# A change to a kernel

A Trainium2 kernel in raw Bass. Each change is traced through the code before it is run; then its result is given, and at the end why.

## The inputs

From the reference program:

~~~python
kernel_name = 'mk_conv_attn_hybrid_d2_conv_nchw2048_r4_cdaf0f'
~~~

The reference program's inputs, by name, type and shape:

~~~text
x: float32 [8, 512, 16, 16]
L0_conv_cfc_w: float32 [512, 3]
L0_conv_bn_w: float32 [512]
L0_conv_bn_b: float32 [512]
L1_attn_w_q: float32 [512, 512]
L1_attn_w_k: float32 [512, 512]
L1_attn_w_v: float32 [512, 512]
L1_attn_w_o: float32 [512, 512]
L1_ffn_gate_w: float32 [8, 512]
L1_ffn_wg: float32 [8, 512, 256]
L1_ffn_wu: float32 [8, 512, 256]
L1_ffn_wd: float32 [8, 256, 512]
L1_ffn_sg: float32 [512, 512]
L1_ffn_su: float32 [512, 512]
L1_ffn_sd: float32 [512, 512]
~~~

## The kernel

This version passes the check below. Parts that the changes do not touch are left out, as marked.

~~~python
from contextlib import ExitStack
import numpy as np
import concourse.bass as bass
from concourse import mybir
B, C, S = 8, 512, 256
NH, D = 16, 32
E, I = 8, 256
IS = 512
P = 128
CB = C // P
TT = S // P
NT = B * TT
# ... lines 13 to 20 left out
NTILES = (2 * B * S + E * (P - 1)) // P
# ... lines 22 to 25 left out
fp32r = mybir.dt.float32r
fp16 = mybir.dt.float16
i32 = mybir.dt.int32
u32 = mybir.dt.uint32
# ... lines 30 to 51 stand in the diff
        self.base = 0
    def up(self):
        self.n += 1
        return self.value()
    def value(self):
        return self.n + self.base
    def enter(self, turn, per):
        self.start, self.per = self.n, per
        self.base = turn * per
    def leave(self, turns):
        assert self.n - self.start == self.per, (self.n - self.start, self.per)
        self.n += (turns - 1) * self.per
        self.base = 0
def layer_kernel(nc, x, params, wqkvo, gate, ws, wgu, wd, out):
    ctx = ExitStack()
    with ctx:
        def sb(name, shape, dt=fp32, scope=ctx):
            return scope.enter_context(nc.sbuf_tensor(name, shape, dt))
        x2_rows = nc.dram_tensor("x2_rows", [B * S, C], fp32, kind="Internal").ap()
        x2_cols = nc.dram_tensor("x2_cols", [B * P, CB * S], fp32, kind="Internal").ap()
# ... lines 72 to 74 left out
        ones = sb("ones", [P, P])
        before = sb("before", [P, P])
        iota_f = sb("iota_f", [P, P])
        token_f = sb("token_f", [P, 2 * NT])
        maxes = sb("maxes", [P, NT, 8])
        topi = sb("topi", [P, NT, 8])
        w12 = sb("w12", [P, 2, NT])
        slots = sb("slots", [P, 2 * NT], u32)
        ids = sb("ids", [P, NTILES], u32)
        tile_expert = sb("tile_expert", [1, NTILES], u32)
        a_scope = ExitStack()
        sw_h = sb("sw_h", [P, 3, CB * C], fp32r, a_scope)
        sw_l = sb("sw_l", [P, 3, CB * C], fp32r, a_scope)
# ... lines 88 to 94 stand in the diff
        kT = sb("kT", [P, CB, S], fp32, a_scope)
        v = sb("v", [P, TT, C], fp32, a_scope)
        probs = sb("probs", [P, 4, 2 * 384], fp32, a_scope)
        rden = sb("rden", [P, S], fp32, a_scope)
        att = sb("att", [P, S], fp32, a_scope)
# ... lines 100 to 105 stand in the diff
        idx8 = sb("idx8", [P, TT, 8], u32, a_scope)
        mean_var = sb("mean_var", [P, TT, 2], fp32, a_scope)
        bn6 = sb("bn6", [P, TT, 6], fp32, a_scope)
        var_eps = sb("var_eps", [P, TT], fp32, a_scope)
# ... lines 110 to 137 left out
        es = sb("es", [P, I])
        eh = sb("eh", [P, I])
        ehT = sb("ehT", [P, I])
        yo = sb("yo", [P, 3, C])
# ... lines 142 to 156 stand in the diff
        masked = sb("masked", [P, 2 * NT, E], fp32, b_scope)
        cmp = sb("cmp", [P, E, NT], fp32, b_scope)
        cmp8 = sb("cmp8", [P, 2, E, E], fp32, b_scope)
        s8 = sb("s8", [P, 4, E], fp32, b_scope)
        te = sb("te", [1, NTILES, E], fp32, b_scope)
        te_f = sb("te_f", [1, NTILES], fp32, b_scope)
        ex = sb("ex", [P, 4, NT], fp32, b_scope)
# ... lines 164 to 171 left out
        PS = [scores[:, i, :] for i in range(4)]
        PS += [ctx.enter_context(nc.psum_tensor(f"PS{i}", [P, 512], fp32))[:, :] for i in range(4, 8)]
        score_bank, od_bank, ring_bank = PS[0:4], PS[4], PS[5:8]
        gu_bank, dn_bank = PS[0:2], PS[2:4]
        route_bank, ids_bank = PS[4], PS[5]
# ... lines 177 to 185 left out
        dve_step, pool_step, act_step = sem("dve_step"), sem("pool_step"), sem("act_step")
# ... lines 187 to 194 left out
        var1_ready, rstd1_ready, var2_ready, rstd2_ready = (
            sem("var1_ready"), sem("rstd1_ready"), sem("var2_ready"), sem("rstd2_ready"))
        xn_ready, xt_h_done, x2_ready = sem("xn_ready"), sem("xt_h_done"), sem("x2_ready")
        ring_full = [sem(f"ring_full{k}") for k in range(RING)]
        ring_free = [sem(f"ring_free{k}") for k in range(RING)]
        scores_full, tanh_done, exp_done, mask_done = (
# ... lines 201 to 203 left out
        x2_stored, x2T_stored = sem("x2_stored"), sem("x2T_stored")
        attention_over = sem("attention_over")
        wgu_loaded, wd_loaded = sem("wgu_loaded"), sem("wd_loaded")
        xc_loaded, xb_h_done, xb_l_done = sem("xc_loaded"), sem("xb_h_done"), sem("xb_l_done")
        gu_full, silu_done, h_done, hh_done, hl_done = (
            sem("gu_full"), sem("silu_done"), sem("h_done"), sem("hh_done"), sem("hl_done"))
        dn_full, dn_free = sem("dn_full"), sem("dn_free")
        chosen_ready, prefix_full, gap_exp = (
            sem("chosen_ready"), sem("prefix_full"), sem("gap_exp"))
        onehot_ready, ids_full, ids_ready, experts_ready = (
            sem("onehot_ready"), sem("ids_full"), sem("ids_ready"), sem("experts_ready"))
# ... lines 215 to 225 left out
        def stand_alone(eng):
            eng.sem_inc(wait_carrier, 1)
        def tile_at(b, tt):
            return at(T, b)[:, tt * C:(tt + 1) * C]
        def filled(part, item, s):
            k, used = ring(part, item, s)
            return ring_full[k], used + 1
        def emptied(part, item, s):
            k, used = ring(part, item, s)
            return ring_free[k], used + 1
# ... lines 236 to 243 left out
        def _(sp):
# ... lines 245 to 247 left out
            for k in range(NW):
                if k >= 3:
                    sp.wait_ge(wlo_done, k - 2)
                sp.dma_start(stage[:, k % 3, :], chunk_of(k, wqkvo, ws)).then_inc(stage_loaded[k % 3], 16)
            def store_x2(b):
                sp.wait_ge(x2_ready, b + 1)
                sp.dma_start(x2_rows[bass.ds(b * S, S), :].rearrange("(t p) c -> p t c", p=P),
# ... lines 255 to 273 stand in the diff
                sp.wait_ge(xb_l_done, b)
                sp.dma_start(xc[:, :], x2_cols[bass.ds(b * P, P), :]).then_inc(xc_loaded, 16)
                sp.dma_start(at(wgu_sb, b), at(wgu, b)).then_inc(wgu_loaded, 16)
            sp.wait_ge(dn_full, B)
            for e in range(E):
                sp.dma_start(at(wd_sb, e), at(wd, e)).then_inc(wd_loaded, 16)
            with sp.Fori(0, NTILES // 3) as i:
                for k in range(3):
                    sp.wait_ge(yo_ready, 3 * i + k + 1)
                    sp.dma_start(y_slots[bass.ds((3 * i + k) * P, P), :], yo[:, k, :]).then_inc(yo_stored[k], 16)
            with sp.Fori(0, NT // 4) as i:
                for k in range(4):
                    sp.wait_ge(fin_ready, 4 * i + k + 1)
                    sp.dma_start(out[bass.ds((4 * i + k) * P, P), :], fin[:, k, 1, :]).then_inc(out_stored[k], 16)
            for k in range(4):
                sp.wait_ge(out_stored[k], 16 * (NT // 4))
        @block.gpsimd
        def _(pool):
# ... lines 292 to 297 left out
            ):
                pool.affine_select(out=t, in_=t, compare_op=op, fill=fill, base=base, pattern=pattern,
                                   channel_multiplier=mult).then_inc(consts_done, 1)
# ... lines 301 to 310 left out
            for k in range(NW):
                pool.wait_ge(whi_done, k + 1)
                pool.tensor_tensor(chunk_of(k, w_l, sw_l), stage[:, k % 3, :],
                                   chunk_of(k, w_h, sw_h).bitcast(fp32), ALU.subtract).then_inc(wlo_done, 1)
# ... lines 315 to 317 left out
            def rstd_of(var_ready, rstd_ready, b):
                pool.wait_ge(var_ready, b + 1)
                pool.tensor_tensor(rstd[:, :], var_eps[:, :], powers[:, 0:TT], ALU.pow).then_inc(rstd_ready, 1)
# ... lines 321 to 325 left out
                    ins = pool.affine_select(out=t, in_=t, compare_op=ALU.is_ge, fill=0.0, base=0,
                                             pattern=[[0, 2], [1, P]], channel_multiplier=-1)
                ins.then_inc(mask_done, 1)
            def att_low(b, c):
# ... lines 330 to 338 stand in the diff
                mask(b, 5)
                mask(b, 6)
                att_low(b, 1)
# ... lines 342 to 352 stand in the diff
                    pool.wait_ge(hh_done, CB * b + j + 1)
                    pool.tensor_tensor(hl[:, j, :], hf[:, j % 2, :], hh[:, j, :].bitcast(fp32),
                                       ALU.subtract).then_inc(hl_done, 1)
            with pool.Fori(0, B) as b:
                hidden_low_of(b)
            pool.wait_ge(ids_ready, 1)
            for t in range(NTILES):
                if t >= 3:
                    pool.wait_ge(xT_full, t - 2)
                pool.indirect_dma_start(xg[:, t % 3, :], None, x2_rows[:, :],
                                        bass.IndirectOffsetOnAxis(ids[:, t:t + 1], 0)).then_inc(xg_loaded[t % 3], 16)
            for k in range(3):
                pool.wait_ge(yo_stored[k], 16 * (NTILES // 3))
# ... lines 366 to 373 left out
        def _(act):
            act.dma_start(prm[:, :], params).then_inc(prm_loaded, 16)
            act.dma_start(gate_sb[:, :, :], gate).then_inc(gate_loaded, 16)
            for k in range(NW):
                act.wait_ge(stage_loaded[k % 3], 16 * (k // 3 + 1))
                act.activation(chunk_of(k, w_h, sw_h), stage[:, k % 3, :], ACT.Copy).then_inc(whi_done, 1)
            act.wait_ge(z_ready, 1)
            act.activation(small[:, 15, :], small[:, 14, :], ACT.Exp, scale=-1.0).then_inc(ez_ready, 1)
            def tokens(part, b, s):
                for tt in range(TT):
                    act.wait_ge(*filled(part, f"YT{tt}", s))
                    k, _ = ring(part, f"YT{tt}", s)
                    act.activation(tile_at(b, tt), ring_bank[k], ACT.Copy).then_inc(ring_free[k], 1)
            def xt_high(part, s):
                for h in range(2):
                    act.wait_ge(*filled(part, f"XN{h}", s))
                    k, _ = ring(part, f"XN{h}", s)
                    act.activation(xt_h[:, 2 * h:2 * h + 2, :].rearrange("p c s -> p (c s)"), ring_bank[k],
                                   ACT.Copy).then_inc(xt_h_done, 1)
            def values(part, s):
                for tt in range(TT):
                    act.wait_ge(*filled(part, f"V{tt}", s))
                    k, _ = ring(part, f"V{tt}", s)
                    act.activation(v[:, tt, :], ring_bank[k], ACT.Copy).then_inc(ring_free[k], 1)
            def soft(b, p, first=False):
                act.wait_ge(scores_full, 8 * b + p + 1)
                if not (first and p < 4):
                    act.wait_ge(pv_done, 4 * b + p // 2 - 1)
                act.activation(probs[:, p % 4, :].rearrange("p (h q) -> p h q", h=2),
                               scores[:, 2 * (p % 2):2 * (p % 2) + 2, 0:384], ACT.Tanh,
                               scale=1.0 / (np.sqrt(D) * SOFTCAP)).then_inc(tanh_done, 1)
                act.wait_ge(tanh_done, 8 * b + p + 1)
                act.activation(probs[:, p % 4, :], probs[:, p % 4, :], ACT.Exp, scale=SOFTCAP).then_inc(exp_done, 1)
            def att_high(b, c):
                act.wait_ge(att_ready, 4 * b + c + 1)
                act.activation(att_h[:, c, :], att[:, :], ACT.Copy).then_inc(att_h_done, 1)
            def x2_transposed(part, s):
                for h in range(2):
# ... lines 412 to 465 stand in the diff
            def gated(t):
                act.wait_ge(egu_full, t + 1)
                act.activation(es[:, :], egu_bank[:, 0:I], ACT.Silu).then_inc(esilu_done, 1)
            act.wait_ge(dn_full, B)
# ... lines 470 to 475 left out
        def _(dve):
            n = Steps()
            def fill(t, value):
                dve.memset(t, value).then_inc(fills_done, 1)
# ... lines 480 to 500 left out
            def step_of(ins):
                ins.then_inc(dve_step, 1)
                return n.up()
# ... lines 504 to 606 left out
            def affine(b):
                xb = at(T, b).rearrange("p (k s) -> p k s", k=CB)
                ab, bb = coefA[:, bass.ds(b * CB, CB)], coefB[:, bass.ds(b * CB, CB)]
                for k in range(CB):
                    ins = dve.tensor_scalar(front[:, k * S:(k + 1) * S], xb[:, k, :], ab[:, k:k + 1], bb[:, k:k + 1],
                                            ALU.mult, ALU.add)
                ins.then_inc(y_ready, 1)
# ... lines 614 to 628 left out
            def first_norm(part, b, s):
                for tt in range(TT):
                    dve.wait_ge(*emptied(part, f"YT{tt}", s))
                layernorm(front, b, var1_ready, rstd1_ready).then_inc(xn_ready, 1)
            def xt_low(part, b, s):
                for h in range(2):
                    dve.wait_ge(xt_h_done, 2 * b + h + 1)
                    k, _ = ring(part, f"XN{h}", s)
                    dve.tensor_tensor(xt_l[:, 2 * h:2 * h + 2, :].rearrange("p c s -> p (c s)"), ring_bank[k],
                                      xt_h[:, 2 * h:2 * h + 2, :].rearrange("p c s -> p (c s)").bitcast(fp32),
                                      ALU.subtract).then_inc(ring_free[k], 1)
            def project_out(part, item, s):
                dve.wait_ge(*filled(part, item, s))
                k, _ = ring(part, item, s)
                h = int(item[1])
                dst = (qT if item[0] == "Q" else kT)[:, 2 * h:2 * h + 2, :].rearrange("p c s -> p (c s)")
                dve.tensor_copy(dst, ring_bank[k]).then_inc(ring_free[k], 1)
            def normalise(b, c, first=False):
                dve.wait_ge(pv_done, 4 * b + c + 1)
                dve.wait_ge(dve_step, step_of(dve.reciprocal(rden[:, :], od_bank[:, S:2 * S])))
                if not first:
                    dve.wait_ge(att_l_done, 4 * b + c)
                dve.tensor_tensor(att[:, :], od_bank[:, 0:S], rden[:, :], ALU.mult).then_inc(att_ready, 1)
            def gate_top(part, b, s):
                dve.wait_ge(*filled(part, "GT", s))
                k, _ = ring(part, "GT", s)
                dve.tensor_copy(lg[:, :], ring_bank[k][:, 0:TT * E]).then_inc(ring_free[k], 1)
                dve.wait_ge(*emptied(part, "GT", s))
# ... lines 657 to 659 left out
                dve.wait_ge(dve_step, n.value())
# ... lines 661 to 663 left out
                dve.wait_ge(dve_step, n.value())
                step_of(dve.tensor_copy(maxes[:, bass.ds(b * TT, TT), :], top8[:, :, :]))
                dve.wait_ge(dve_step, step_of(dve.tensor_copy(topi[:, bass.ds(b * TT, TT), :], idx8[:, :, :])))
            def second(part, b, s, first=False):
                for tt in range(TT):
                    dve.wait_ge(*filled(part, f"OP{tt}", s))
                    k, _ = ring(part, f"OP{tt}", s)
                    dve.tensor_tensor(tile_at(b, tt), ring_bank[k], tile_at(b, tt),
                                      ALU.add).then_inc(ring_free[k], 1)
                for tt in range(TT):
                    dve.wait_ge(*emptied(part, f"OP{tt}", s))
# ... lines 675 to 732 stand in the diff
                for k, d in enumerate((1, 2, 4, 8)):
                    dst = R[k % 2]
                    step_of(dve.tensor_copy(dst[:, 0:d, :], src[:, 0:d, :]))
# ... lines 736 to 742 stand in the diff
                dve.wait_ge(dve_step, step_of(dve.tensor_tensor(
                    cmp[:, :, :], s8[:, 0, :].unsqueeze(2).to_broadcast([P, E, NT]),
                    iota_f[:, 0:NT].unsqueeze(1).to_broadcast([P, E, NT]), ALU.is_gt)))
                step_of(dve.tensor_reduce(s8[:, 1, :], cmp[:, :, :], AX.X, ALU.add))
                dve.wait_ge(dve_step, step_of(dve.tensor_tensor(
                    cmp8[:, 0, :, :], iota_f[:, 0:E].unsqueeze(1).to_broadcast([P, E, E]),
                    iota_f[:, 0:E].unsqueeze(2).to_broadcast([P, E, E]), ALU.is_lt)))
                dve.wait_ge(dve_step, step_of(dve.tensor_tensor(
# ... lines 751 to 756 stand in the diff
                    step_of(dve.tensor_tensor(masked[:, j * NT:(j + 1) * NT, :], picked[:, j, :, :], R[0], ALU.mult))
                dve.wait_ge(dve_step, n.value())
                dve.wait_ge(dve_step, step_of(dve.tensor_reduce(slot_f[:, 0, :], masked[:, :, :], AX.X, ALU.add)))
                step_of(dve.tensor_copy(slots[:, :], slot_f[:, 0, :]))
                dve.wait_ge(dve_step, step_of(dve.tensor_copy(slot_i[:, 0, :], slot_f[:, 0, :])))
                step_of(dve.tensor_scalar(slot_i[:, 1, :], slot_i[:, 0, :], 7, None, ALU.logical_shift_right))
# ... lines 763 to 801 stand in the diff
            def hidden_T(t):
                dve.wait_ge(hT_full, t + 1)
                dve.tensor_copy(ehT[:, :], hT_bank[:, 0:I]).then_inc(hT_ready, 1)
# ... lines 805 to 817 left out
            dve.wait_ge(dn_free, B)
# ... lines 819 to 838 left out
        def _(pe):
# ... lines 840 to 869 left out
            def y_transposes(part, b, s):
                pe.wait_ge(y_ready, b + 1)
                for tt in range(TT):
                    bank, full = begin(part, f"YT{tt}", s)
                    for k in range(CB):
                        ins = pe.transpose(bank[:, k * P:(k + 1) * P], front[:, k * S + tt * P:k * S + (tt + 1) * P],
                                           ident[:, :])
                    ins.then_inc(full, 1)
            def transposes(part, name, src, s):
                for h in range(2):
                    bank, full = begin(part, f"{name}{h}", s)
                    for k in range(2):
                        for tt in range(TT):
                            at_c = tt * C + (2 * h + k) * P
                            ins = pe.transpose(bank[:, k * S + tt * P:k * S + (tt + 1) * P], src[:, at_c:at_c + P],
                                               ident[:, :])
                    ins.then_inc(full, 1)
            def wslice(t, j, k, lo_, hi_):
                return t[:, j, k * C + lo_:k * C + hi_]
            def heads_projection(part, item, s):
                j = "QK".index(item[0])
                bank, full = begin(part, item, s)
                for m in range(2):
                    lo_ = (2 * int(item[1]) + m) * P
                    ins = triple(bank[:, m * S:(m + 1) * S], range(CB),
                                 lambda k, a: wslice((w_h, w_l)[a], j, k, lo_, lo_ + P),
                                 lambda k, a: (xt_h, xt_l)[a][:, k, :])
                ins.then_inc(full, 1)
            def values_projection(part, s, tt):
                bank, full = begin(part, f"V{tt}", s)
                triple(bank, range(CB), lambda k, a: (xt_h, xt_l)[a][:, k, tt * P:(tt + 1) * P],
                       lambda k, a: wslice((w_h, w_l)[a], 2, k, 0, C)).then_inc(full, 1)
            def head_scores(b, p, first):
                if not (first and p < 2):
                    pe.wait_ge(tanh_done, 8 * b + p - 1)
                for h in (2 * p, 2 * p + 1):
                    bank, c, r = score_bank[2 * (p % 2) + h % 2], h // HC, D * (h % HC)
                    pe.matmul(bank[:, 0:S], kT[r:r + D, c, 0:P], qT[r:r + D, c, :], start=True, stop=True)
                    ins = pe.matmul(bank[:, S:S + P], kT[r:r + D, c, P:S], qT[r:r + D, c, P:S], start=True, stop=True)
                ins.then_inc(scores_full, 1)
            def head_values(b, c, first):
# ... lines 911 to 922 left out
            def out_projection(part, b):
                pe.wait_ge(att_l_done, 4 * b + 4)
                for tt in range(TT):
# ... lines 926 to 934 stand in the diff
                for tt in range(TT):
                    for k in range(CB):
                        ins = pe.matmul(bank[:, tt * E:(tt + 1) * E], x2T[:, k * S + tt * P:k * S + (tt + 1) * P],
                                        gate_sb[:, k, :], start=k == 0, stop=k == CB - 1)
                ins.then_inc(full, 1)
# ... lines 940 to 1001 stand in the diff
                bank = gu_bank[j % 2]
                for g in range(2):
                    ins = triple(bank[:, g * S:(g + 1) * S], range(CB),
                                 lambda k, a: wslice((sw_h, sw_l)[a], g, k, j * P, (j + 1) * P),
                                 lambda k, a: (xb_h, xb_l)[a][:, k, :])
                ins.then_inc(gu_full, 1)
            def down_chunk(b, j, first):
                pe.wait_ge(hl_done, CB * b + j + 1)
                if j == 0 and not first:
                    pe.wait_ge(dn_free, b)
                for tt in range(TT):
                    for m, (a, c) in enumerate(((0, 0), (0, 1), (1, 0))):
                        ins = pe.matmul(dn_bank[tt], (hh, hl)[a][:, j, tt * P:(tt + 1) * P],
                                        wslice((sw_h, sw_l)[c], 2, j, 0, C), start=j == 0 and m == 0,
# ... lines 1016 to 1037 stand in the diff
                    ins = pe.transpose(xT_bank[:, c * P:(c + 1) * P], xg[:, k, c * P:(c + 1) * P], ident[:, :])
                ins.then_inc(xT_full, 1)
            def expert_hidden(t, e):
                pe.wait_ge(xT_ready, t + 1)
# ... lines 1042 to 1087 left out
def kernel(**inputs):
# ... lines 1089 to 1108 left out
    ins, args = {}, []
# ... lines 1110 to 1116 left out
    tokens = r.results[0]["out_tokens"]
    return np.ascontiguousarray(tokens.reshape(B, S, C).transpose(0, 2, 1)).reshape(B, C, 16, 16)
~~~

## The check

Each version is built for the chip and then run in the instruction-level simulator with its race detector on. The run must end, and the outputs must be finite and agree with the reference within bounds. A version can fail by a data race, a semaphore race, a deadlock, NaN or inf, wrong values, a read of memory that it has not written, or a refusal by the build. The simulator fills memory that was never written with NaN and refuses most reads of bytes that still belong to an earlier tile.

## Change 1, to the kernel above

~~~diff
--- before.py
+++ after.py
@@ -30,22 +30,26 @@
 ALU = mybir.AluOpType
 ACT = mybir.ActivationFunctionType
 AX = mybir.AxisListType
-FRONT_ONLY = ["YT0", "YT1", "XN0", "XN1", "Q0", "K0", "Q1", "K1", "V0", "V1"]
-STEP_FIRST = ["YT0", "YT1", "XN0", "XN1", "Q0", "K0", "Q1", "K1", "V0", "V1", "OP0", "OP1"]
-STEP_MID = ["YT0", "YT1", "X2T0", "X2T1", "GT", "XN0", "XN1", "Q0", "K0", "Q1", "K1", "V0", "V1", "OP0", "OP1"]
-STEP_LAST = ["X2T0", "X2T1", "GT", "OP0", "OP1"]
-TAIL = ["X2T0", "X2T1", "GT"]
 RING = 3
+STEP = ["XN0", "XN1", "X2T0", "X2T1", "GT", "Q0", "K0", "Q1", "K1", "V0", "V1", "YT0", "YT1", "OP0", "OP1"]
+GATE_ITEMS = ["X2T0", "X2T1", "GT"]
+PARTS = {
+    "lead": (1, ["YT0", "YT1"]),
+    "front": (1, [i for i in STEP[:13] if i not in GATE_ITEMS]),
+    "first": (1, [i for i in STEP if i not in GATE_ITEMS]),
+    "mid": (B - 3, STEP),
+    "late": (1, [i for i in STEP if i[:2] != "YT"]),
+    "last": (1, GATE_ITEMS + ["OP0", "OP1"]),
+    "tail": (1, GATE_ITEMS),
+}
 def ring(part, item, b):
-    order, first, per = {
-        "front": (FRONT_ONLY, 0, 0),
-        "first": (STEP_FIRST, len(FRONT_ONLY), 0),
-        "mid": (STEP_MID, len(FRONT_ONLY) + len(STEP_FIRST), len(STEP_MID) // RING),
-        "last": (STEP_LAST, len(FRONT_ONLY) + len(STEP_FIRST) + (B - 2) * len(STEP_MID), 0),
-        "tail": (TAIL, len(FRONT_ONLY) + len(STEP_FIRST) + (B - 2) * len(STEP_MID) + len(STEP_LAST), 0),
-    }[part]
-    n = first + order.index(item)
-    return n % RING, n // RING + ((b - 1) * per if per else 0)
+    n = 0
+    for name, (steps, items) in PARTS.items():
+        if name == part:
+            break
+        n += steps * len(items)
+    n += items.index(item)
+    return n % RING, n // RING + ((b - 1) * (len(items) // RING) if part == "mid" else 0)
 class Steps:
     def __init__(self):
         self.n = 0
@@ -88,7 +92,6 @@
         w_h = sb("w_h", [P, 4, CB * C], fp32r, a_scope)
         w_l = sb("w_l", [P, 4, CB * C], fp32r, a_scope)
         front = sb("front", [P, CB * S], fp32, a_scope)
-        x2 = sb("x2", [P, TT * C], fp32, a_scope)
         xt_h = sb("xt_h", [P, CB, S], fp32r, a_scope)
         xt_l = sb("xt_l", [P, CB, S], fp32r, a_scope)
         qT = sb("qT", [P, CB, S], fp32, a_scope)
@@ -100,6 +103,7 @@
         att_h = sb("att_h", [P, CB, S], fp32r, a_scope)
         att_l = sb("att_l", [P, CB, S], fp32r, a_scope)
         x2T = sb("x2T", [P, CB * S], fp32, a_scope)
+        x2 = sb("x2", [P, TT * C], fp32, a_scope)
         gate_sb = sb("gate_sb", [P, CB, E], fp32, a_scope)
         lg = sb("lg", [P, TT * E], fp32, a_scope)
         top8 = sb("top8", [P, TT, 8], fp32, a_scope)
@@ -142,15 +146,15 @@
         sw_words = 2 * 3 * CB * C
         sb("gap", [P, sw_words - (E * (I // P) * C + C + 3 * I + 3 * C)])
         wgu_sb = sb("wgu_sb", [P, E, CB * 2 * I])
-        xg = sb("xg", [P, 3, C])
         b_scope = ExitStack()
         xc = sb("xc", [P, CB * S], fp32, b_scope)
         xb_h = sb("xb_h", [P, CB, S], fp32r, b_scope)
         xb_l = sb("xb_l", [P, CB, S], fp32r, b_scope)
+        hh = sb("hh", [P, CB, S], fp32r, b_scope)
+        hl = sb("hl", [P, CB, S], fp32r, b_scope)
         sg = sb("sg", [P, 2, S], fp32, b_scope)
         hf = sb("hf", [P, 2, S], fp32, b_scope)
-        hh = sb("hh", [P, CB, S], fp32r, b_scope)
-        hl = sb("hl", [P, CB, S], fp32r, b_scope)
+        xg = sb("xg", [P, 3, C], fp32, b_scope)
         picked = sb("picked", [P, 2, NT, E], fp32, b_scope)
         chosen = sb("chosen", [P, NT, E], fp32, b_scope)
         r4 = sb("r4", [P, 4, NT, E], fp32, b_scope)
@@ -255,19 +259,23 @@
                              x2[:, :].rearrange("p (t c) -> p t c", t=TT)).then_inc(x2_stored, 16)
             def store_x2T(part, b, s):
                 sp.wait_ge(*emptied(part, "X2T0", s))
+                stand_alone(sp)
                 sp.wait_ge(*emptied(part, "X2T1", s))
                 sp.dma_start(x2_cols[bass.ds(b * P, P), :], x2T[:, :]).then_inc(x2T_stored, 16)
             store_x2(0)
-            with sp.Fori(1, B - 1) as b:
+            with sp.Fori(1, B - 2) as b:
                 store_x2T("mid", b - 1, b)
                 store_x2(b)
+            store_x2T("late", B - 3, B - 2)
+            store_x2(B - 2)
+            sp.wait_ge(*filled("late", "XN1", B - 2))
+            sp.wait_ge(x2T_stored, 16)
+            sp.dma_start(xc[:, :], x2_cols[0:P, :]).then_inc(xc_loaded, 16)
             store_x2T("last", B - 2, B - 1)
             store_x2(B - 1)
             store_x2T("tail", B - 1, B)
-            sp.wait_ge(attention_over, 1)
+            sp.wait_ge(gu_full, 1)
             sp.wait_ge(x2T_stored, 16 * B)
-            sp.wait_ge(x2_stored, 16 * B)
-            sp.dma_start(xc[:, :], x2_cols[0:P, :]).then_inc(xc_loaded, 16)
             sp.dma_start(at(wgu_sb, 0), at(wgu, 0)).then_inc(wgu_loaded, 16)
             with sp.Fori(1, B) as b:
                 sp.wait_ge(xc_loaded, 16 * b)
@@ -330,9 +338,7 @@
                 pool.wait_ge(att_h_done, 4 * b + c + 1)
                 pool.tensor_tensor(att_l[:, c, :], att[:, :], att_h[:, c, :].bitcast(fp32),
                                    ALU.subtract).then_inc(att_l_done, 1)
-            def step(b, has_front):
-                if has_front:
-                    rstd_of(var1_ready, rstd1_ready, b + 1)
+            def step(b, has_next):
                 for p in range(5):
                     mask(b, p)
                 att_low(b, 0)
@@ -342,11 +348,15 @@
                 mask(b, 7)
                 att_low(b, 2)
                 att_low(b, 3)
+                if has_next:
+                    rstd_of(var1_ready, rstd1_ready, b + 2)
                 rstd_of(var2_ready, rstd2_ready, b)
             rstd_of(var1_ready, rstd1_ready, 0)
+            rstd_of(var1_ready, rstd1_ready, 1)
             step(0, True)
-            with pool.Fori(1, B - 1) as b:
+            with pool.Fori(1, B - 2) as b:
                 step(b, True)
+            step(B - 2, False)
             step(B - 1, False)
             def hidden_low_of(b):
                 for j in range(CB):
@@ -412,54 +422,63 @@
                     act.wait_ge(*filled(part, f"X2T{h}", s))
                     k, _ = ring(part, f"X2T{h}", s)
                     act.activation(x2T[:, 512 * h:512 * (h + 1)], ring_bank[k], ACT.Copy).then_inc(ring_free[k], 1)
-            def step(part, b, has_front, has_back):
+            def step(part, b, has_front, has_back, has_next):
                 first = isinstance(b, int) and b == 0
                 soft(b, 0, first)
+                soft(b, 1, first)
                 if has_front:
-                    tokens(part, b + 1, b)
-                soft(b, 1, first)
+                    xt_high(part, b)
+                soft(b, 2, first)
+                soft(b, 3, first)
                 if has_back:
                     x2_transposed(part, b)
-                soft(b, 2, first)
-                soft(b, 3, first)
-                if has_front:
-                    xt_high(part, b)
                 soft(b, 4, first)
                 att_high(b, 0)
                 soft(b, 5, first)
+                att_high(b, 1)
                 soft(b, 6, first)
-                att_high(b, 1)
                 soft(b, 7, first)
                 att_high(b, 2)
                 att_high(b, 3)
                 if has_front:
                     values(part, b)
+                if has_next:
+                    tokens(part, b + 2, b)
                 if has_back:
                     act.wait_ge(x2T_stored, 16 * b)
-            tokens("front", 0, 0)
+            def split_high(b):
+                act.wait_ge(xc_loaded, 16 * (b + 1))
+                act.activation(xb_h[:, :, :].rearrange("p c s -> p (c s)"), xc[:, :], ACT.Copy).then_inc(xb_h_done, 1)
+            tokens("lead", 0, 0)
             xt_high("front", 0)
             values("front", 0)
+            tokens("front", 1, 0)
             act.wait_ge(wlo_done, NW)
-            step("first", 0, True, False)
-            with act.Fori(1, B - 1) as b:
-                step("mid", b, True, True)
-            step("last", B - 1, False, True)
+            step("first", 0, True, False, True)
+            with act.Fori(1, B - 2) as b:
+                step("mid", b, True, True, True)
+            step("late", B - 2, True, True, False)
+            split_high(0)
+            step("last", B - 1, False, True, False)
+            def gated_shared(b, j):
+                act.wait_ge(gu_full, CB * b + j + 1)
+                act.activation(sg[:, j % 2, :], gu_bank[j % 2][:, 0:S], ACT.Silu).then_inc(silu_done, 1)
+                act.wait_ge(h_done, CB * b + j + 1)
+                act.activation(hh[:, j, :], hf[:, j % 2, :], ACT.Copy).then_inc(hh_done, 1)
+            gated_shared(0, 0)
+            gated_shared(0, 1)
             x2_transposed("tail", B)
+            gated_shared(0, 2)
+            gated_shared(0, 3)
+            split_high(1)
             act.wait_ge(attention_over, 1)
             act.activation(ex[:, 1, :], ex[:, 0, :], ACT.Exp).then_inc(gap_exp, 1)
-            def shared(b, first=False):
-                act.wait_ge(xc_loaded, 16 * (b + 1))
-                if not first:
-                    act.wait_ge(gu_full, CB * b)
-                act.activation(xb_h[:, :, :].rearrange("p c s -> p (c s)"), xc[:, :], ACT.Copy).then_inc(xb_h_done, 1)
+            with act.Fori(1, B - 1) as b:
                 for j in range(CB):
-                    act.wait_ge(gu_full, CB * b + j + 1)
-                    act.activation(sg[:, j % 2, :], gu_bank[j % 2][:, 0:S], ACT.Silu).then_inc(silu_done, 1)
-                    act.wait_ge(h_done, CB * b + j + 1)
-                    act.activation(hh[:, j, :], hf[:, j % 2, :], ACT.Copy).then_inc(hh_done, 1)
-            shared(0, True)
-            with act.Fori(1, B) as b:
-                shared(b)
+                    gated_shared(b, j)
+                split_high(b + 1)
+            for j in range(CB):
+                gated_shared(B - 1, j)
             def x_transposed(t):
                 act.wait_ge(xT_full, t + 1)
                 act.activation(xgT[:, :], xT_bank, ACT.Copy).then_inc(xT_ready, 1)
@@ -675,58 +694,86 @@
                 if not first:
                     dve.wait_ge(x2_stored, 16 * b)
                 layernorm(x2, b, var2_ready, rstd2_ready).then_inc(x2_ready, 1)
-            def step(part, b, has_front, has_back):
+            def split_low(b):
+                dve.wait_ge(xb_h_done, b + 1)
+                dve.tensor_tensor(xb_l[:, :, :].rearrange("p c s -> p (c s)"), xc[:, :],
+                                  xb_h[:, :, :].rearrange("p c s -> p (c s)").bitcast(fp32),
+                                  ALU.subtract).then_inc(xb_l_done, 1)
+            def step(part, b, has_front, has_back, has_next):
                 first = isinstance(b, int) and b == 0
                 if has_front:
-                    affine(b + 1)
-                    first_norm(part, b + 1, b)
+                    xt_low(part, b + 1, b)
+                normalise(b, 0, first)
                 if has_back:
                     gate_top(part, b - 1, b)
                 if has_front:
-                    xt_low(part, b + 1, b)
-                normalise(b, 0, first)
-                if has_front:
                     project_out(part, "Q0", b)
-                    project_out(part, "K0", b)
                 normalise(b, 1)
                 if has_front:
+                    project_out(part, "K0", b)
+                if has_next:
+                    affine(b + 2)
+                normalise(b, 2)
+                if has_front:
                     project_out(part, "Q1", b)
+                normalise(b, 3)
+                if has_front:
                     project_out(part, "K1", b)
-                normalise(b, 2)
-                normalise(b, 3)
+                if has_next:
+                    first_norm(part, b + 2, b)
+                if not (has_front or has_next):
+                    split_low(0)
                 second(part, b, b, first)
             affine(0)
-            first_norm("front", 0, 0)
+            first_norm("lead", 0, 0)
             xt_low("front", 0, 0)
+            affine(1)
             for item in ("Q0", "K0", "Q1", "K1"):
                 project_out("front", item, 0)
-            step("first", 0, True, False)
-            with dve.Fori(1, B - 1) as b:
+            first_norm("front", 1, 0)
+            step("first", 0, True, False, True)
+            with dve.Fori(1, B - 2) as b:
                 n.enter(b - 1, 18)
-                step("mid", b, True, True)
-                n.leave(B - 2)
-            step("last", B - 1, False, True)
+                step("mid", b, True, True, True)
+                n.leave(B - 3)
+            step("late", B - 2, True, True, False)
+            step("last", B - 1, False, True, False)
+            def hidden_shared(b, j, first=False):
+                dve.wait_ge(silu_done, CB * b + j + 1)
+                if not (first and j < 2):
+                    dve.wait_ge(hl_done, CB * b + j - 1)
+                dve.tensor_tensor(hf[:, j % 2, :], gu_bank[j % 2][:, S:2 * S], sg[:, j % 2, :],
+                                  ALU.mult).then_inc(h_done, 1)
+            def add_shared(b):
+                dve.wait_ge(dn_full, b + 1)
+                for tt in range(TT):
+                    ins = dve.tensor_tensor(tile_at(b, tt), dn_bank[tt], tile_at(b, tt), ALU.add)
+                ins.then_inc(dn_free, 1)
+            hidden_shared(0, 0, True)
+            hidden_shared(0, 1, True)
             gate_top("tail", B - 1, B)
+            hidden_shared(0, 2)
+            hidden_shared(0, 3)
             dve.wait_ge(x2_stored, 16 * B)
             dve.wait_ge(x2T_stored, 16 * B)
             dve.tensor_tensor(ex[:, 0, :], maxes[:, :, 1], maxes[:, :, 0], ALU.subtract).then_inc(attention_over, 1)
-            def first_part():
-                for j in range(2):
-                    step_of(dve.tensor_tensor(
-                        picked[:, j, :, :], iota_f[:, 0:E].unsqueeze(1).to_broadcast([P, NT, E]),
-                        topi[:, :, j:j + 1].to_broadcast([P, NT, E]), ALU.is_equal))
-                dve.wait_ge(dve_step, n.value())
-                dve.tensor_tensor(chosen[:, :, :], picked[:, 0, :, :], picked[:, 1, :, :],
-                                  ALU.add).then_inc(chosen_ready, 1)
-                dve.wait_ge(gap_exp, 1)
-                dve.wait_ge(dve_step, step_of(dve.tensor_scalar(ex[:, 2, :], ex[:, 1, :], 1.0, None, ALU.add)))
-                dve.wait_ge(dve_step, step_of(dve.reciprocal(w12[:, 0, :], ex[:, 2, :])))
-                step_of(dve.tensor_tensor(w12[:, 1, :], w12[:, 0, :], ex[:, 1, :], ALU.mult))
-            def second_part():
-                R = [r4[:, k, :, :] for k in range(4)]
-                prefix = route_bank[:, 0:P].rearrange("p (t e) -> p t e", e=E)
+            for j in range(2):
+                step_of(dve.tensor_tensor(
+                    picked[:, j, :, :], iota_f[:, 0:E].unsqueeze(1).to_broadcast([P, NT, E]),
+                    topi[:, :, j:j + 1].to_broadcast([P, NT, E]), ALU.is_equal))
+            dve.wait_ge(dve_step, n.value())
+            dve.tensor_tensor(chosen[:, :, :], picked[:, 0, :, :], picked[:, 1, :, :],
+                              ALU.add).then_inc(chosen_ready, 1)
+            split_low(1)
+            dve.wait_ge(gap_exp, 1)
+            dve.wait_ge(dve_step, step_of(dve.tensor_scalar(ex[:, 2, :], ex[:, 1, :], 1.0, None, ALU.add)))
+            dve.wait_ge(dve_step, step_of(dve.reciprocal(w12[:, 0, :], ex[:, 2, :])))
+            step_of(dve.tensor_tensor(w12[:, 1, :], w12[:, 0, :], ex[:, 1, :], ALU.mult))
+            R = [r4[:, k, :, :] for k in range(4)]
+            prefix = route_bank[:, 0:P].rearrange("p (t e) -> p t e", e=E)
+            total, running = R[3], R[1]
+            def running_sums():
                 dve.wait_ge(prefix_full, 1)
-                total = R[3]
                 step_of(dve.tensor_copy(total, route_bank[:, P:2 * P].rearrange("p (t e) -> p t e", e=E)))
                 dve.wait_ge(dve_step, n.value())
                 src = total
@@ -736,7 +783,7 @@
                     step_of(dve.tensor_tensor(dst[:, d:NT, :], src[:, d:NT, :], src[:, 0:NT - d, :], ALU.add))
                     dve.wait_ge(dve_step, n.value())
                     src = dst
-                running = src
+            def expert_starts():
                 dve.wait_ge(dve_step, step_of(dve.tensor_tensor(R[0], running, total, ALU.subtract)))
                 dve.wait_ge(dve_step, step_of(dve.tensor_tensor(R[2], prefix, R[0], ALU.add)))
                 dve.wait_ge(dve_step, step_of(dve.tensor_scalar(s8[:, 0, :], running[:, NT - 1, :], 1.0 / P, None, ALU.mult)))
@@ -751,6 +798,7 @@
                     cmp8[:, 1, :, :], cmp8[:, 0, :, :], s8[:, 1, :].unsqueeze(1).to_broadcast([P, E, E]), ALU.mult)))
                 dve.wait_ge(dve_step, step_of(dve.tensor_reduce(s8[:, 2, :], cmp8[:, 1, :, :], AX.X, ALU.add)))
                 dve.wait_ge(dve_step, step_of(dve.tensor_scalar(s8[:, 3, :], s8[:, 2, :], float(P), None, ALU.mult)))
+            def pair_slots():
                 dve.wait_ge(dve_step, step_of(dve.tensor_tensor(
                     R[0], R[2], s8[:, 3, :].unsqueeze(1).to_broadcast([P, NT, E]), ALU.add)))
                 for j in range(2):
@@ -763,39 +811,49 @@
                 dve.wait_ge(dve_step, step_of(dve.tensor_scalar(slot_i[:, 2, :], slot_i[:, 0, :], P - 1, None,
                                                                 ALU.bitwise_and)))
                 dve.wait_ge(dve_step, step_of(dve.tensor_copy(slot_f[:, 1:3, :], slot_i[:, 1:3, :])))
+            def tile_experts():
                 dve.wait_ge(dve_step, step_of(dve.tensor_tensor(
                     te[:, :, :], iota_f[0:1, 0:NTILES].unsqueeze(2).to_broadcast([1, NTILES, E]),
                     s8[0:1, 2, :].unsqueeze(1).to_broadcast([1, NTILES, E]), ALU.is_ge)))
                 dve.wait_ge(dve_step, step_of(dve.tensor_reduce(te_f[:, :], te[:, :, :], AX.X, ALU.add)))
                 dve.tensor_scalar(tile_expert[:, :], te_f[:, :], -1.0, None, ALU.add).then_inc(experts_ready, 1)
-                for c in range(2 * NT):
+            def one_hots(part):
+                for c in range(part * NT // 4, (part + 1) * NT // 4):
                     dve.tensor_scalar(oh_lo[:, c, :], iota_f[:, :], slot_f[:, 2, c:c + 1], None, ALU.is_equal)
                     ins = dve.tensor_scalar(oh_hi[:, c, 0:NTILES], iota_f[:, 0:NTILES], slot_f[:, 1, c:c + 1],
                                             token_f[:, c:c + 1], ALU.is_equal, ALU.mult)
                 ins.then_inc(onehot_ready, 1)
-            def shared(b, first=False):
-                dve.wait_ge(xb_h_done, b + 1)
-                dve.tensor_tensor(xb_l[:, :, :].rearrange("p c s -> p (c s)"), xc[:, :],
-                                  xb_h[:, :, :].rearrange("p c s -> p (c s)").bitcast(fp32),
-                                  ALU.subtract).then_inc(xb_l_done, 1)
+            hidden_shared(1, 0)
+            add_shared(0)
+            running_sums()
+            hidden_shared(1, 1)
+            expert_starts()
+            hidden_shared(1, 2)
+            pair_slots()
+            hidden_shared(1, 3)
+            split_low(2)
+            tile_experts()
+            for b in (2, 3):
                 for j in range(CB):
-                    dve.wait_ge(silu_done, CB * b + j + 1)
-                    if not (first and j < 2):
-                        dve.wait_ge(hl_done, CB * b + j - 1)
-                    dve.tensor_tensor(hf[:, j % 2, :], gu_bank[j % 2][:, S:2 * S], sg[:, j % 2, :],
-                                      ALU.mult).then_inc(h_done, 1)
-                dve.wait_ge(dn_full, b + 1)
-                for tt in range(TT):
-                    ins = dve.tensor_tensor(tile_at(b, tt), dn_bank[tt], tile_at(b, tt), ALU.add)
-                ins.then_inc(dn_free, 1)
-            first_part()
-            shared(0, True)
-            second_part()
-            shared(1)
-            dve.wait_ge(ids_full, 1)
-            dve.tensor_copy(ids[:, :], ids_bank[:, 0:NTILES]).then_inc(ids_ready, 1)
-            with dve.Fori(2, B) as b:
-                shared(b)
+                    hidden_shared(b, j)
+                    if j == 0:
+                        add_shared(b - 1)
+                    if j == CB - 1:
+                        split_low(b + 1)
+                    one_hots(CB * (b - 2) + j)
+            with dve.Fori(4, B - 1) as b:
+                for j in range(CB):
+                    hidden_shared(b, j)
+                    if j == 0:
+                        add_shared(b - 1)
+                split_low(b + 1)
+            for j in range(CB):
+                hidden_shared(B - 1, j)
+                if j == 0:
+                    add_shared(B - 2)
+                    dve.wait_ge(ids_full, 1)
+                    dve.tensor_copy(ids[:, :], ids_bank[:, 0:NTILES]).then_inc(ids_ready, 1)
+            add_shared(B - 1)
             def hidden(t):
                 dve.wait_ge(esilu_done, t + 1)
                 dve.tensor_tensor(eh[:, :], egu_bank[:, I:2 * I], es[:, :], ALU.mult).then_inc(eh_ready, 1)
@@ -926,9 +984,10 @@
                     bank, full = begin(part, f"OP{tt}", b)
                     triple(bank, range(CB), lambda k, a: (att_h, att_l)[a][:, k, tt * P:(tt + 1) * P],
                            lambda k, a: wslice((w_h, w_l)[a], 3, k, 0, C)).then_inc(full, 1)
-            def gate_logits(part, b, s):
+            def gate_transposes(part, b, s):
                 pe.wait_ge(x2_ready, b + 1)
                 transposes(part, "X2T", x2, s)
+            def gate_logits(part, s):
                 bank, full = begin(part, "GT", s)
                 pe.wait_ge(*emptied(part, "X2T0", s))
                 pe.wait_ge(*emptied(part, "X2T1", s))
@@ -940,62 +999,61 @@
             def front_transposes(part, b, s):
                 pe.wait_ge(xn_ready, b + 1)
                 transposes(part, "XN", front, s)
+            def front_split(part, s):
                 pe.wait_ge(*emptied(part, "XN0", s))
                 pe.wait_ge(*emptied(part, "XN1", s))
-            def step(part, b, has_front, has_back):
+            def step(part, b, has_front, has_back, has_next):
                 first = isinstance(b, int) and b == 0
                 head_scores(b, 0, first)
                 head_scores(b, 1, first)
                 if has_front:
-                    y_transposes(part, b + 1, b)
-                if has_back:
-                    gate_logits(part, b - 1, b)
+                    front_transposes(part, b + 1, b)
                 head_scores(b, 2, first)
                 head_scores(b, 3, first)
+                head_values(b, 0, first)
+                if has_back:
+                    gate_transposes(part, b - 1, b)
+                head_scores(b, 4, first)
+                if has_back:
+                    gate_logits(part, b)
                 if has_front:
-                    pe.wait_ge(xn_ready, b + 2)
-                    transposes(part, "XN", front, b)
-                head_values(b, 0, first)
-                head_scores(b, 4, first)
-                if has_front:
-                    pe.wait_ge(*emptied(part, "XN0", b))
-                    pe.wait_ge(*emptied(part, "XN1", b))
+                    front_split(part, b)
                     heads_projection(part, "Q0", b)
                 head_scores(b, 5, first)
+                head_values(b, 1, first)
                 if has_front:
                     heads_projection(part, "K0", b)
-                head_values(b, 1, first)
                 head_scores(b, 6, first)
                 head_scores(b, 7, first)
+                head_values(b, 2, first)
                 if has_front:
                     heads_projection(part, "Q1", b)
-                    heads_projection(part, "K1", b)
-                head_values(b, 2, first)
                 head_values(b, 3, first)
                 if has_front:
+                    heads_projection(part, "K1", b)
                     values_projection(part, b, 0)
                     values_projection(part, b, 1)
+                if has_next:
+                    y_transposes(part, b + 2, b)
                 out_projection(part, b)
-            y_transposes("front", 0, 0)
+            y_transposes("lead", 0, 0)
             front_transposes("front", 0, 0)
+            front_split("front", 0)
             pe.wait_ge(wlo_done, NW)
             for item in ("Q0", "K0", "Q1", "K1"):
                 heads_projection("front", item, 0)
             values_projection("front", 0, 0)
             values_projection("front", 0, 1)
+            y_transposes("front", 1, 0)
             for item in ("Q1", "K1", "V0", "V1", "Q0", "K0"):
                 pe.wait_ge(*emptied("front", item, 0))
             pe.wait_ge(gate_loaded, 16)
-            step("first", 0, True, False)
-            with pe.Fori(1, B - 1) as b:
-                step("mid", b, True, True)
-            step("last", B - 1, False, True)
-            gate_logits("tail", B - 1, B)
-            pe.wait_ge(*emptied("tail", "GT", B))
-            pe.wait_ge(chosen_ready, 1)
-            rhs = chosen[:, :, :].rearrange("p t e -> p (t e)")
-            pe.matmul(route_bank[:, 0:P], before[:, :], rhs, start=True, stop=True)
-            pe.matmul(route_bank[:, P:2 * P], ones[:, :], rhs, start=True, stop=True).then_inc(prefix_full, 1)
+            step("first", 0, True, False, True)
+            with pe.Fori(1, B - 2) as b:
+                step("mid", b, True, True, True)
+            step("late", B - 2, True, True, False)
+            pe.wait_ge(*emptied("late", "V1", B - 2))
+            step("last", B - 1, False, True, False)
             def hidden_chunk(b, j, first):
                 if not (first and j < 2):
                     pe.wait_ge(h_done, CB * b + j - 1)
@@ -1016,22 +1074,39 @@
                                         stop=j == CB - 1 and m == 2)
                 if j == CB - 1:
                     ins.then_inc(dn_full, 1)
-            def shared(b, first=False):
+            def shared(b):
                 pe.wait_ge(xb_l_done, b + 1)
-                hidden_chunk(b, 0, first)
+                hidden_chunk(b, 0, False)
+                down_chunk(b - 1, CB - 1, False)
                 for j in range(1, CB):
-                    hidden_chunk(b, j, first)
-                    down_chunk(b, j - 1, first)
-                down_chunk(b, CB - 1, first)
-            shared(0, True)
-            shared(1)
-            pe.wait_ge(onehot_ready, 1)
+                    hidden_chunk(b, j, False)
+                    down_chunk(b, j - 1, False)
+            pe.wait_ge(xb_l_done, 1)
+            pe.wait_ge(tanh_done, 8 * B)
+            hidden_chunk(0, 0, True)
+            hidden_chunk(0, 1, True)
+            down_chunk(0, 0, True)
+            gate_transposes("tail", B - 1, B)
+            hidden_chunk(0, 2, True)
+            gate_logits("tail", B)
+            down_chunk(0, 1, True)
+            hidden_chunk(0, 3, True)
+            down_chunk(0, 2, True)
+            pe.wait_ge(*emptied("tail", "GT", B))
+            pe.wait_ge(chosen_ready, 1)
+            rhs = chosen[:, :, :].rearrange("p t e -> p (t e)")
+            pe.matmul(route_bank[:, 0:P], before[:, :], rhs, start=True, stop=True)
+            pe.matmul(route_bank[:, P:2 * P], ones[:, :], rhs, start=True, stop=True).then_inc(prefix_full, 1)
+            with pe.Fori(1, 4) as b:
+                shared(b)
+            pe.wait_ge(onehot_ready, 2 * CB)
             for c in range(2 * NT):
                 ins = pe.matmul(ids_bank[:, 0:NTILES], oh_lo[:, c, :], oh_hi[:, c, 0:NTILES], start=c == 0,
                                 stop=c == 2 * NT - 1)
             ins.then_inc(ids_full, 1)
-            with pe.Fori(2, B) as b:
+            with pe.Fori(4, B) as b:
                 shared(b)
+            down_chunk(B - 1, CB - 1, False)
             def gather_T(t, k, turn):
                 pe.wait_ge(xg_loaded[k], 16 * (turn + 1))
                 for c in range(CB):
~~~

### Trace

1. Hunks in order.
- Ring tables: `STEP`, `PARTS`, `ring()` are new; they touch ring banks PS5..7, `ring_full`, `ring_free`.
- `x2` moves behind `x2T`. `xg` moves into `b_scope`; `hh`, `hl` move ahead of `sg`, `hf`.
- SP: a `stand_alone`, a "late" part, an early `xc` load, `wgu_sb` gated by `gu_full`.
- Pool: the front rstd runs two batches ahead, at the step's end.
- ACT: reordered step, `split_high`, `gated_shared`.
- DVE: reordered step, `split_low(0)` inside "last", routing split into pieces between `hidden_shared` calls, eight `one_hots`.
- PE: reordered step, V1 wait, tail interleaved with shared batch 0, `down_chunk` lagging one chunk.

2. Ring numbering. Sizes are lead 2, front 10, first 12, mid 5×15, late 13, last 5, tail 3. Starts are 0, 2, 12, 24, 99, 112, 117; the end is 120. Mid starts at 24, a multiple of 3, and advances 5 per bank per trip, matching `(b - 1) * (len(items) // RING)`. The PE order in mid is XN0, XN1, X2T0, X2T1, GT, Q0, K0, Q1, K1, V0, V1, YT0, YT1, OP0, OP1, exactly `STEP`. Front (n=2..11) and late (99..111) match as well. The numbering holds.

3. Does any step deadlock on a bank? Mid b=1: XN0 (24) needs YT1 (21), freed by ACT in step 0; X2T1 (27) needs XN0, freed by `xt_low`, first on DVE. GT (28) needs XN1. Q0 (29) needs X2T0, freed by ACT after soft 3. K1 (32) needs Q0. YT0 (35) needs K1, which DVE frees before `first_norm`. OP0 (37) needs V1, OP1 (38) needs YT0; ACT frees both. ACT's `x2_transposed` sits before soft 4, and the PE issues its transposes before `head_scores(b, 4)`. Pool's mask 6 precedes `att_low(b, 1)`; soft 6 needs scores 6, which need tanh 4, not `normalise(b, 2)`. No cycle.

4. Can Q or K overwrite heads still in use? Q0/K0 fill chunks 0 and 1, heads 0..7, read by pairs 0..3; the PE issues Q0 after `head_scores(b, 4)`. Q1/K1 fill chunks for pairs 4..7 and are issued after scores 7. The skill's TensorE page says matmuls complete in program order, so the filled semaphore covers the old reads.

5. Are q, k and v ready for the next step? In mid, YT0 needs K1 and OP0 needs V1, so the PE has already waited. In late, OP0 (110) needs K1 (107), but OP1 (111) only needs V0 (108). These bank waits leave `v` tile 1 out, and the line `pe.wait_ge(*emptied("late", "V1", B - 2))` orders it.

6. `front` now holds the batch two ahead. `affine(b + 2)` writes it on DVE after `xt_low`, which waits `xt_h_done` for both halves, itself behind XN1 filled. `first_norm` waits both YT emptied. Batches: prelude 0 and 1, first 2, mid b=1..5 gives 3..7. Pool serves var1 0, 1, then (2, var2 0), (3, var2 1) up to (7, var2 5), then var2 6, 7. DVE runs `first_norm(b + 2)` before `second(b)`, the same order, so shared `var_eps` and `rstd` stay paired.

7. Step counts: mid keeps the same function set, so 18 stands; the loop `Fori(1, B - 2)` has 5 trips and `n.leave(B - 3)` is 5.

8. Overlays, in words. The gap formula fills 12288 words of `sw_h`/`sw_l`; `wgu_sb` is 8·4·512 = 16384, equal to `w_h` plus `w_l`. Then `xc` lies on `front` (1024), `xb_h` on `xt_h`, `xb_l` on `xt_l`, `hh` on `qT`, `hl` on `kT`, `sg`+`hf` on `v`, `xg` and `picked` on `probs`.

9. Is the early `xc` load safe? The last write of `front` is `first_norm(7)` in step 5, the last read is the late XN transposes; SP waits `filled("late", "XN1", B - 2)`. It also waits `x2T_stored` 16; could mixed increments meet it? ACT waits `16 * b` at each step's end before freeing the next X2T, so the stores are serial, and 80 had arrived before the sixth was issued. That closes it.

10. `split_high(0)` writes over `xt_h` after ACT's late `values`, which waited V1 filled, the last reader. `split_low(0)` follows `xb_h_done`. ACT blocks there on `xc_loaded`, behind `store_x2(6)`, needing `x2_ready` 7; `second(6)` needs only OP from the PE and rstd from Pool. No loop back to ACT.

11. `sg`, `hf`, `hh`, `hl` are written after `gu_full` 1, behind the last PE reads of `v`, `qT`, `kT`. `wgu_sb` waits `gu_full` 1, behind the last `w_h` read. Banks 0..3 switch use after `pe.wait_ge(tanh_done, 8 * B)`, so tanh reads are finished.

12. Tail by hand. PE: chunks 0 and 1, `down_chunk(0, 0)` on `hl_done` 1, X2T, chunk 2 on `h_done` 1, GT, down 1, chunk 3 on `h_done` 2, down 2. ACT: gated 0, 1, X2T, gated 2, 3, `split_high(1)`, `attention_over`. DVE: hidden 0, 1, GT, hidden 2, 3, then `attention_over`, `chosen_ready`, `split_low(1)`. `split_high(1)` needs `xc_loaded` 32, and SP needs `xb_l_done` 1 and eight X2T stores (5+1+1+1). Every wait has an earlier source.

13. Does batch 1's `xb_h` destroy batch 0's input? `gated_shared(0, 3)` waits `gu_full` 4 first; `split_low(1)` waits `xb_h_done` 2 after it. Later trips repeat with 8, 12 and so on.

14. Shared loop. b=1: chunk 0 waits `h_done` 3, `down_chunk(0, 3)` raises `dn_full` 1, chunk 1, then `down_chunk(1, 0)` waits `dn_free` 1 from `add_shared(0)`, right after `hidden_shared(1, 0)`. After b=3 the PE waits `onehot_ready` 8; DVE's last share follows `hidden_shared(3, 3)` and `split_low(4)`, both fed by chunks already issued. Last: b=7, `down_chunk(7, 3)`, `dn_full` 8, `add_shared(7)`.

15. Routing: four shifts alternate R0, R1, R0, R1, so `running` = R[1] is right. One-hot parts are 4 columns each, 0..31, equal to 2·NT. `one_hots` reads `slot_f` after `pair_slots` waited its copy. The one-hot buffers may cover `x2`/`x2T`; the DVE had waited `x2_stored` and `x2T_stored` to 16·B and GT filled. `route_bank` and `ids_bank` follow DVE reads and GT emptied.

16. `xg` is gathered after `ids_ready`, past all `probs` use; removed `x2_stored` on SP is kept by DVE ahead of `ids`. Anything allocated after `b_scope` closes is in left-out lines; the printed `fin` users come after `yo_stored`.

17. No fault was found. The riskiest access is the early `xc` write over `front`, closed by SP's XN1 wait; next is `v` in "last", closed by the V1 wait. The forecast is a pass, with the residue in unprinted allocation lines.

Verdict before the run: it passes the check (chance of passing: 84 in 100).

### Result

The version passed the check.

## Why change 1 passed

A near version failed with a data race:

~~~text
RaceCondition: Single-core race (core 0)
WRITE(qT) without proper synchronization with prior op READ(qT) which is PE instruction #310, but this WRITE is only synchronized with PE instructions through #309.
Prior Instruction I-2701 :  PE Matmult wait:S[tanh_done]>=6 out=[dt.float32@scores_set+1024:[[2048, 128], [1, 256]]] in=[dt.float32@qT_set+66304:[[1024, 32], [1, 256]], dt.float32@kT_set+66304:[[1024, 32], [1, 128]]] start_tensor_calc=True stop_tensor_calc=True tile_size=(32, 128) tile_position=(64, 0) 
[cut]
~~~

From that version to this one:

~~~diff
--- before.py
+++ after.py
@@ -260,4 +260,5 @@
             def store_x2T(part, b, s):
                 sp.wait_ge(*emptied(part, "X2T0", s))
+                stand_alone(sp)
                 sp.wait_ge(*emptied(part, "X2T1", s))
                 sp.dma_start(x2_cols[bass.ds(b * P, P), :], x2T[:, :]).then_inc(x2T_stored, 16)
@@ -711,11 +712,12 @@
                 if has_front:
                     project_out(part, "K0", b)
-                    project_out(part, "Q1", b)
                 if has_next:
                     affine(b + 2)
                 normalise(b, 2)
                 if has_front:
+                    project_out(part, "Q1", b)
+                normalise(b, 3)
+                if has_front:
                     project_out(part, "K1", b)
-                normalise(b, 3)
                 if has_next:
                     first_norm(part, b + 2, b)
@@ -1023,12 +1025,11 @@
                     heads_projection(part, "K0", b)
                 head_scores(b, 6, first)
-                if has_front:
-                    heads_projection(part, "Q1", b)
                 head_scores(b, 7, first)
                 head_values(b, 2, first)
                 if has_front:
-                    heads_projection(part, "K1", b)
+                    heads_projection(part, "Q1", b)
                 head_values(b, 3, first)
                 if has_front:
+                    heads_projection(part, "K1", b)
                     values_projection(part, b, 0)
                     values_projection(part, b, 1)
~~~

The near version broke in the reuse of `qT` while the last head pair is still unread. Pair 7 covers heads 14 and 15, chunk 3 at rows 64 and 96. `project_out` for Q1 overwrites chunks 2 and 3.

The near version issued `heads_projection(part, "Q1", b)` before `head_scores(b, 7, first)`, and DVE copied Q1 out before `normalise(b, 2)`. Its message fits: the read waits `tanh_done` >= 6, which is pair 7 of batch 0, at tile position (64, 0), head 14. The write knew PE only through #309, likely the end of the Q1 projection; the read was #310. The shown part of the message does not name the writer; in the printed code only `project_out` writes `qT`, and only its Q1 call writes chunk 3.

Here Q1 is issued after `head_scores(b, 7, first)` and `head_values(b, 2, first)`, so `dve.wait_ge(*filled(part, item, s))` covers those reads. The Trainium skill's TensorE page says matmuls complete in program order. The DVE order helps too: Q1 now follows `normalise(b, 2)`, whose `pv_done` wait is for a value after pair 7; the increment itself is in left-out lines. The added `stand_alone(sp)` is an increment on SP and touches no `qT`.

The rule, from the message: a write must be ordered after every earlier read of the same bytes.

On a chip. No chip run of this version is shown, and a pass in the simulator leaves that open.

The trace in hindsight. The forecast was right, and step 4 decided it: "Q1/K1 fill chunks for pairs 4..7 and are issued after scores 7", with the completion order behind it. The near run shows the race when Q1 is issued before scores 7 and DVE copies it out before `normalise(b, 2)`; it does not show that both moves were needed.

Step 10 is false where it says "second(6) needs only OP from the PE and rstd from Pool". It also runs `dve.wait_ge(x2_stored, 16 * b)`, here 96, which SP's six earlier x2 stores supply, so its conclusion stands.

Step 17 ranked the `xc` write and `v` highest and left the Q1 reuse out. The pass settles the deadlock and overlay doubts for the simulator. Steps 3 and 5 rest on the left-out body of `begin`, step 7 on left-out step counts, steps 15 and 16 partly on left-out allocations.

To carry over. When projections are moved among reads of the buffer that they refill, check that the semaphore the copy-out waits on is raised on the reading engine by an instruction that completes after the last old read.
